# A change to a kernel

A Trainium2 kernel in Tile for eight cores. Each change is traced through the code before it is run; then its result is given, and at the end why.

## The inputs

From the reference program:

~~~python
kernel_name = 'mk_prb_d1_jaxref_r8_8adad0'
~~~

The reference program's inputs, by name, type and shape, before any split over the cores:

~~~text
L0_attn_x: bfloat16 [2, 1024, 256]
L0_attn_Wq_sem: bfloat16 [256, 512]
L0_attn_Wk_sem: bfloat16 [256, 128]
L0_attn_Wq_geo: bfloat16 [256, 512]
L0_attn_Wk_geo: bfloat16 [256, 128]
L0_attn_Wv: bfloat16 [256, 256]
L0_attn_Wo: bfloat16 [1024, 256]
L0_attn_logit_scale: bfloat16 [16]
L0_ffn_router_w: bfloat16 [16, 256]
L0_ffn_expert_bias: bfloat16 [16]
L0_ffn_gate_proj: bfloat16 [16, 256, 224]
L0_ffn_up_proj: bfloat16 [16, 256, 224]
L0_ffn_down_proj: bfloat16 [16, 224, 256]
~~~

## The kernel

This version passes the check below.

~~~python
import numpy as np
import ml_dtypes
from concourse import mybir, bass
BF = mybir.dt.bfloat16
F32 = mybir.dt.float32
AF = mybir.ActivationFunctionType
ALU = mybir.AluOpType
AX = mybir.AxisListType
NEG = -1.0e9
def input_shard_spec():
    return {"L0_attn_x": ("core_a", None, None)}
def _tables():
    p = np.arange(128)
    ident = np.eye(128, dtype=np.float32)
    ind = np.zeros((128, 2, 7), np.float32)
    for t in range(128):
        ind[t, 0, t // 32] = 1 / 64
    for t in range(96):
        ind[t, 1, 4 + t // 32] = 1 / 64
    selg = np.zeros((128, 4, 128), np.float32)
    for hh in range(2):
        for half in range(2):
            for m in range(128):
                selg[half * 64 + (2 * hh + m // 64) * 16 + m % 16, hh * 2 + half, m] = 1
    ms = (np.arange(4)[None] == p[:, None] // 32).astype(np.float32)
    mg = (np.arange(8)[None] == p[:, None] // 16).astype(np.float32)
    mv = np.zeros((128, 4, 8), np.float32)
    for pl in range(4):
        for q in range(128):
            mv[q, pl, 2 * pl + q // 64] = 1
    st1 = np.concatenate([ident, ind.reshape(128, -1), ms, mg], axis=1)
    rep = lambda a, n: np.repeat(a.reshape(128, -1), n, axis=1)
    st2 = np.concatenate([selg.reshape(128, -1), rep(ms, 32), rep(mg, 32), rep(ms, 15), rep(mg, 15), rep(mv, 15)], axis=1)
    inv = 10000.0 ** (-np.arange(16) * 2 / 32.0)
    cs, dm, dynf = [], [], []
    for c in range(4):
        pos0 = 224 * c + np.arange(128)
        pos1 = np.concatenate([224 * c + 128 + np.arange(96), 896 + 32 * c + np.arange(32)])
        pos = np.concatenate([pos0, pos1, 896 + np.arange(128)]).astype(np.float64)
        ang = inv[p % 16][:, None] * pos[None]
        mS = np.full((128, 2, 15), NEG, np.float32)
        vis = np.ones((128, 2), np.float32)
        corr = np.ones((128, 2), np.float32)
        for tt, ps in enumerate((pos0, pos1)):
            for t in range(128):
                for j in range(14):
                    if 64 * j + 63 <= ps[t]:
                        mS[t, tt, j] = 0
                if ps[t] < 63:
                    vis[t, tt] = 0
                    corr[t, tt] = 15.0 / 142.0
        corr[96:, 1] = 0
        mL = np.zeros((128, 143), np.float32)
        mL[:, 14] = NEG
        for r in range(128):
            q = 32 * c + r % 32
            mL[r, 15 + q + 1:] = NEG
        cs.append(np.concatenate([np.cos(ang), np.sin(ang)], axis=1))
        dm.append(np.concatenate([mS.reshape(128, -1), mL], axis=1))
        dynf.append(np.concatenate([vis, corr], axis=1))
    b = ml_dtypes.bfloat16
    return st1.astype(b), st2.astype(b), np.stack(cs).astype(b), np.stack(dm).astype(b), np.stack(dynf).astype(np.float32)
def kernel(tc, ins, outs):
    with (
        tc.sbuf_pool(name="sb", bufs=1) as sb,
        tc.sbuf_pool(name="wk", bufs=3) as wk,
        tc.psum_pool(name="pacc", bufs=1) as pacc,
        tc.psum_pool(name="pgu", bufs=2) as pgu,
        tc.psum_pool(name="pat", bufs=3) as pat,
    ):
        rx = sb.tile([128, 3, 8, 7], BF, name="rx")
        yall = [sb.tile([128, 8, 256], BF, name=f"yall{t}") for t in range(2)]
        with tc.collective(
            replica_groups=[list(range(8))], shared_outs=[rx[:], yall[0][:], yall[1][:]], sems=3
        ) as cc, tc.manual_schedule():
            _body(tc, ins, outs, cc, rx, yall, sb, wk, pacc, pgu, pat)
def _body(tc, ins, outs, cc, rx, yall, sb, wk, pacc, pgu, pat):
    nc = tc.nc
    x = ins["L0_attn_x"]
    names = ("st1", "st2", "cs", "dm", "dynf")
    tabs = dict(zip(names, _tables()))
    T = {n: nc.inline_tensor(a, name="tab_" + n) for n, a in tabs.items()}
    xa = sb.tile([128, 3, 256], BF, name="xa")
    st1 = sb.tile([128, 154], BF, name="st1")
    st2 = sb.tile([128, tabs["st2"].shape[1]], BF, name="st2")
    cst = sb.tile([128, 768], BF, name="cst")
    dm = sb.tile([128, 173], BF, name="dm")
    dynf = sb.tile([128, 4], F32, name="dynf")
    wqs = sb.tile([128, 2, 512], BF, name="wqs")
    wqg = sb.tile([128, 2, 512], BF, name="wqg")
    wks = sb.tile([128, 2, 128], BF, name="wks")
    wkg = sb.tile([128, 2, 128], BF, name="wkg")
    wv = sb.tile([128, 2, 256], BF, name="wv")
    wo = sb.tile([128, 8, 256], BF, name="wo")
    wr = sb.tile([16, 256], BF, name="wr")
    biasb = sb.tile([128, 16], BF, name="biasb")
    lsb = sb.tile([128, 16], BF, name="lsb")
    W = [[sb.tile([128, 2, 4, 224], BF, name=f"w{a}{g}") for g in range(4)] for a in range(2)]
    stg = [[sb.tile([128, 4, 2, 224], BF, name=f"stg{a}{g}") for g in range(4)] for a in range(2)]
    wd = sb.tile([128, 4, 7, 256], BF, name="wd")
    kview = lambda n: ins[n][:, :].rearrange("(p k) n -> p k n", k=2)
    nc.sync.dma_start(out=xa[:, 2], in_=x[0, 896:1024, :])
    nc.scalar.dma_start(out=st1[:], in_=T["st1"][:, :])
    pid = nc.sync.partition_id()
    c224 = nc.sync.snap((pid & 3) * 224)
    nc.scalar.dma_start(out=wkg[:], in_=kview("L0_attn_Wk_geo"))
    nc.sync.dma_start(out=xa[:, 0], in_=x[0, bass.ds(c224, 128), :])
    apid = nc.scalar.partition_id()
    a224 = nc.scalar.snap((apid & 3) * 224)
    c32 = nc.sync.snap((pid & 3) * 32)
    nc.sync.dma_start(out=xa[96:128, 1], in_=x[0, bass.ds(c32 + 896, 32), :])
    nc.scalar.dma_start(out=xa[0:96, 1], in_=x[0, bass.ds(a224 + 128, 96), :])
    nc.sync.dma_start(out=wqg[:], in_=kview("L0_attn_Wq_geo"))
    c = nc.sync.snap(pid & 3)
    dyn = lambda t: t[bass.ds(c, 1), :, :].rearrange("o p n -> p (o n)")
    nc.sync.dma_start(out=wr[:], in_=ins["L0_ffn_router_w"][:, :])
    nc.sync.dma_start(out=cst[:], in_=dyn(T["cs"]))
    def load_gu(g):
        for a, n in enumerate(("L0_ffn_gate_proj", "L0_ffn_up_proj")):
            nc.sync.dma_start(
                out=stg[a][g][:].rearrange("p e k i -> p e (k i)"),
                in_=ins[n][4 * g:4 * g + 4].rearrange("e (p k) i -> p e (k i)", k=2))
    def load_d(g):
        nc.sync.dma_start(
            out=wd[:, g].rearrange("p k d -> p (k d)"),
            in_=ins["L0_ffn_down_proj"][4 * g:4 * g + 4].rearrange("e i d -> (e i d)").rearrange("(p f) -> p f", p=128))
    def relay(eng, a, g):
        eng.tensor_copy(out=W[a][g][:], in_=stg[a][g][:].rearrange("p e k i -> p k e i"))
    nc.sync.dma_start(out=biasb[:], in_=ins["L0_ffn_expert_bias"][:].unsqueeze(0).to_broadcast([128, 16]))
    load_gu(0)
    nc.sync.dma_start(out=wqs[:], in_=kview("L0_attn_Wq_sem"))
    nc.sync.dma_start(out=lsb[:], in_=ins["L0_attn_logit_scale"][:].unsqueeze(0).to_broadcast([128, 16]))
    nc.sync.dma_start(out=wv[:], in_=kview("L0_attn_Wv"))
    nc.sync.dma_start(out=wks[:], in_=kview("L0_attn_Wk_sem"))
    load_d(0)
    ident = st1[:, 0:128]
    ms = st1[:, 142:146]
    mg = st1[:, 146:154]
    ind = st1[:, 128:142].rearrange("p (a b) -> p a b", a=2)
    o = 0
    cut = []
    for n in (512, 128, 256, 60, 120, 480):
        cut.append(st2[:, o:o + n])
        o += n
    selg = cut[0].rearrange("p (a b) -> p a b", a=4)
    mqs, mqg, mks, mkg = cut[1:5]
    mvx = cut[5].rearrange("p (a b) -> p a b", a=4)
    cos = cst[:, 0:384]
    sin = cst[:, 384:768]
    mS = dm[:, 0:30].rearrange("p (a b) -> p a b", a=2)
    mL = dm[:, 30:173]
    vis = dynf[:, 0:2]
    corr = dynf[:, 2:4]
    def at(shape, dt, name):
        return pat.tile(shape, dt, name=name, tag="at")
    ones = sb.tile([128, 256], BF, name="ones")
    mhalf = sb.tile([128, 1], F32, name="mhalf")
    movX = sb.tile([128, 2, 143], BF, name="movX")
    movG = sb.tile([128, 143], BF, name="movG")
    OT = sb.tile([128, 8, 128], BF, name="OT")
    warm = sb.tile([128, 1], F32, name="warm")
    nc.vector.memset(ones[:], 1.0)
    nc.gpsimd.memset(mhalf[:], -0.5)
    nc.vector.memset(movG[:, 14:15], 0.0)
    nc.scalar.activation(out=warm[:], in_=ones[:, 0:1], func=AF.Exp)
    dpid = nc.vector.partition_id()
    boff = nc.vector.snap((dpid & 4) * 7)
    def warm_pe(n):
        pw = at([128, 256], F32, "pwarm")
        for i in range(n):
            nc.tensor.matmul(pw[:], lhsT=ones[:, 0:128], rhs=ones[:], start=True, stop=True)
    warm_pe(15)
    lnrs = sb.tile([128, 1], F32, name="lnrs")
    nc.gpsimd.memset(lnrs[:], float(-0.5 * np.log(32.0)))
    st = sb.tile([128, 3, 6], F32, name="st")
    mvr = sb.tile([128, 3, 2], F32, name="mvr")
    ve = sb.tile([128, 3], F32, name="ve")
    rstd = sb.tile([128, 3], F32, name="rstd")
    negm = sb.tile([128, 3], F32, name="negm")
    xn = sb.tile([128, 3, 256], BF, name="xn")
    def stats(t):
        nc.vector.bn_stats(out=st[:, t], in_=xa[:, t])
        nc.vector.bn_aggr(out=mvr[:, t], in_=st[:, t])
        nc.vector.tensor_scalar(out=ve[:, t:t + 1], in0=mvr[:, t, 1:2], scalar1=1e-5, scalar2=None, op0=ALU.add)
        nc.gpsimd.tensor_tensor(out=rstd[:, t:t + 1], in0=ve[:, t:t + 1], in1=mhalf[:], op=ALU.pow)
        nc.vector.tensor_scalar(out=negm[:, t:t + 1], in0=mvr[:, t, 0:1], scalar1=-1.0, scalar2=None, op0=ALU.mult)
    def norm(t):
        nc.vector.tensor_scalar(out=xn[:, t], in0=xa[:, t], scalar1=negm[:, t:t + 1], scalar2=rstd[:, t:t + 1], op0=ALU.add, op1=ALU.mult)
    wkA = sb.tile([128, 2, 2, 4, 16], BF, name="wkA")
    wkB = sb.tile([128, 2, 2, 4, 16], BF, name="wkB")
    wqP = sb.tile([128, 2, 2, 16, 16], BF, name="wqP")
    stats(2)
    norm(2)
    stats(0)
    stats(1)
    norm(0)
    norm(1)
    for kc in range(2):
        src = wkg[:, kc].rearrange("p (v h f) -> p h v f", v=4, h=2)
        nc.scalar.copy(out=wkA[:, kc], in_=src)
        nc.scalar.mul(out=wkB[:, kc, 0], in_=src[:, 1], mul=-1.0)
        nc.scalar.copy(out=wkB[:, kc, 1], in_=src[:, 0])
    for kc in range(2):
        nc.gpsimd.tensor_copy(out=wqP[:, kc], in_=wqg[:, kc].rearrange("p (v h f) -> p h v f", v=16, h=2))
    pxl = at([128, 2, 128], BF, "pxl")
    for kc in range(2):
        nc.tensor.transpose(pxl[:, kc], xn[:, 2, kc::2], ident)
    nc.scalar.copy(out=movX[:, :, 15:143], in_=pxl[:])
    warm_pe(4)
    xT = sb.tile([128, 2, 256], BF, name="xT")
    pxT = at([128, 2, 256], BF, "pxT")
    for t in range(2):
        for kc in range(2):
            nc.tensor.transpose(pxT[:, kc, 128 * t:128 * t + 128], xa[:, t, kc::2], ident)
    nc.scalar.copy(out=xT[:], in_=pxT[:])
    pwr = at([128, 2, 16], BF, "pwr")
    for kc in range(2):
        nc.tensor.transpose(pwr[:, kc], wr[:, kc::2], ident[0:16, 0:16])
    wrT = sb.tile([128, 2, 16], BF, name="wrT")
    nc.scalar.copy(out=wrT[:], in_=pwr[:])
    xnT = sb.tile([128, 2, 256], BF, name="xnT")
    pxn = at([128, 2, 256], BF, "pxn")
    for t in range(2):
        for kc in range(2):
            nc.tensor.transpose(pxn[:, kc, 128 * t:128 * t + 128], xn[:, t, kc::2], ident)
    nc.scalar.copy(out=xnT[:, 0], in_=pxn[:, 0])
    nc.vector.tensor_copy(out=xnT[:, 1], in_=pxn[:, 1])
    plg = at([128, 3, 16], F32, "plg")
    for t in range(2):
        for kc in range(2):
            nc.tensor.matmul(plg[:, t], lhsT=xT[:, kc, 128 * t:128 * t + 128], rhs=wrT[:, kc], start=(kc == 0), stop=(kc == 1))
    for kc in range(2):
        nc.tensor.matmul(plg[:, 2], lhsT=ones[:, 0:128], rhs=wrT[:, kc], start=(kc == 0), stop=(kc == 1))
    pay = sb.tile([128, 3, 7], BF, name="pay")
    pp = at([128, 2, 8], F32, "pp")
    for kc in range(2):
        for t in range(2):
            nc.tensor.matmul(pp[:, kc, 0:7], lhsT=xn[:, t, kc::2], rhs=ind[:, t], start=(t == 0), stop=(t == 1))
        nc.tensor.matmul(pp[:, kc, 7:8], lhsT=xn[:, 2, kc::2], rhs=ones[:, 0:1], start=True, stop=True)
    nc.scalar.copy(out=pay[:, 0:2], in_=pp[:, :, 0:7])
    nc.scalar.copy(out=movX[:, :, 14], in_=pp[:, :, 7])
    pkA = at([128, 384], F32, "pkA")
    pkB = at([128, 384], F32, "pkB")
    for w, ps in ((wkA, pkA), (wkB, pkB)):
        wf = [w[:, kc].rearrange("p a b f -> p (a b f)") for kc in range(2)]
        for kc in range(2):
            nc.tensor.matmul(ps[:, 0:256], lhsT=wf[kc], rhs=xnT[:, kc], start=(kc == 0), stop=(kc == 1))
        for kc in range(2):
            nc.tensor.matmul(ps[:, 256:384], lhsT=wf[kc], rhs=movX[:, kc, 15:143], start=(kc == 0), stop=(kc == 1))
    cs = sb.tile([128, 16], F32, name="csum")
    nc.vector.tensor_copy(out=cs[:], in_=plg[:, 2])
    lg = sb.tile([128, 2, 16], F32, name="lg")
    mx8 = sb.tile([128, 2, 8], F32, name="mx8")
    for t in range(2):
        nc.vector.scalar_tensor_tensor(out=lg[:, t], in0=cs[:], scalar=negm[:, t:t + 1], in1=plg[:, t], op0=ALU.mult, op1=ALU.add)
    for t in range(2):
        nc.vector.scalar_tensor_tensor(out=lg[:, t], in0=lg[:, t], scalar=rstd[:, t:t + 1], in1=biasb[:], op0=ALU.mult, op1=ALU.add)
    for t in range(2):
        nc.vector.max(out=mx8[:, t], in_=lg[:, t])
    ngt = sb.tile([128, 2, 16], F32, name="ngt")
    keep = sb.tile([128, 2, 16], F32, name="keep")
    nc.vector.tensor_tensor(out=ngt[:], in0=lg[:], in1=mx8[:, :, 0:1].to_broadcast([128, 2, 16]), op=ALU.subtract)
    nc.vector.tensor_tensor(out=keep[:], in0=lg[:], in1=mx8[:, :, 3:4].to_broadcast([128, 2, 16]), op=ALU.is_ge)
    ew = sb.tile([128, 2, 16], F32, name="ew")
    nc.scalar.activation(out=ew[:], in_=ngt[:], func=AF.Exp)
    sc = sb.tile([128, 16], F32, name="sc")
    nc.scalar.activation(out=sc[:], in_=lsb[:], func=AF.Exp, bias=lnrs[:])
    scs = sb.tile([128, 4], F32, name="scs")
    scg = sb.tile([128, 2], F32, name="scg")
    tmps = sb.tile([128, 2, 16], F32, name="tmps")
    def d_scale():
        v4 = tmps[:, 0].rearrange("p (a b) -> p a b", a=4)
        v2 = tmps[:, 1].rearrange("p (a b) -> p a b", a=2)
        nc.vector.tensor_tensor(out=v4, in0=sc[:].rearrange("p (a b) -> p a b", a=4), in1=ms.unsqueeze(1).to_broadcast([128, 4, 4]), op=ALU.mult)
        nc.vector.tensor_tensor(out=v2, in0=sc[:].rearrange("p (a b) -> p a b", a=2), in1=mg.unsqueeze(1).to_broadcast([128, 2, 8]), op=ALU.mult)
        nc.vector.tensor_reduce(out=scs[:], in_=v4, axis=AX.X, op=ALU.add)
        nc.vector.tensor_reduce(out=scg[:], in_=v2, axis=AX.X, op=ALU.add)
    ka = wk.tile([128, 384], F32, name="ka")
    kb = wk.tile([128, 384], F32, name="kb")
    kr = wk.tile([128, 224], F32, name="kr")
    krs = wk.tile([128, 7], F32, name="krs")
    nc.vector.tensor_tensor(out=ka[:], in0=pkA[:], in1=cos, op=ALU.mult)
    nc.vector.tensor_tensor(out=kb[:], in0=pkB[:], in1=sin, op=ALU.mult)
    nc.vector.tensor_tensor(out=kr[:], in0=ka[:, 0:224], in1=kb[:, 0:224], op=ALU.add)
    nc.vector.tensor_reduce(out=krs[:], in_=kr[:].rearrange("p (a b) -> p a b", a=7), axis=AX.X, op=ALU.add)
    nc.vector.tensor_scalar(out=pay[:, 2], in0=krs[:], scalar1=1.0 / 64, scalar2=None, op0=ALU.mult)
    cc.remote_dma_broadcast_einops(rx[:], pay[:], remote_sem=cc.sems[0], repeat="R p k f -> S p k R f")
    cc.wait_inc(cc.sems[0], 16, acquire=[rx[:]])
    for a in range(2):
        nc.gpsimd.memset(stg[a][1][:, 0, 0, 0:1], 0.0)
    nc.gpsimd.memset(dynf[:, 0:1], 0.0)
    nc.gpsimd.memset(OT[:], 0.0)
    nc.vector.tensor_tensor(out=ew[:], in0=ew[:], in1=keep[:], op=ALU.mult)
    wsum = sb.tile([128, 2], F32, name="wsum")
    nc.vector.tensor_reduce(out=wsum[:], in_=ew[:], axis=AX.X, op=ALU.add)
    nc.vector.reciprocal(out=wsum[:], in_=wsum[:])
    wx = sb.tile([128, 2, 16, 32], BF, name="wx")
    nc.vector.tensor_scalar(out=wx[:, 0], in0=ew[:, 0].unsqueeze(2).to_broadcast([128, 16, 32]), scalar1=wsum[:, 0:1], scalar2=None, op0=ALU.mult)
    nc.scalar.activation(out=wx[:, 1], in_=ew[:, 1].unsqueeze(2).to_broadcast([128, 16, 32]), func=AF.Copy, scale=wsum[:, 1:2])
    nc.vector.tensor_tensor(out=movG[:, 15:143], in0=ka[:, 256:384], in1=kb[:, 256:384], op=ALU.add)
    relay(nc.vector, 0, 0)
    relay(nc.vector, 1, 0)
    QS = sb.tile([128, 4, 256], BF, name="QS")
    QX = sb.tile([128, 2, 2, 256], BF, name="QX")
    for half in range(2):
        pq = at([128, 2, 256], F32, "pq")
        for hh in range(2):
            for kc in range(2):
                nc.tensor.matmul(pq[:, hh], lhsT=wqP[:, kc, half, 8 * hh:8 * hh + 8].rearrange("p a f -> p (a f)"), rhs=xnT[:, kc], start=(kc == 0), stop=(kc == 1))
        nc.scalar.copy(out=QX[:, half], in_=pq[:])
    pwb = at([128, 4, 256], BF, "pwb")
    wb = sb.tile([128, 4, 256], BF, name="wb")
    for g in range(4):
        for t in range(2):
            nc.tensor.transpose(pwb[:, g, 128 * t:128 * t + 128], wx[:, t, 4 * g:4 * g + 4].rearrange("p a b -> p (a b)"), ident)
    nc.scalar.copy(out=wb[:, 0:2], in_=pwb[:, 0:2])
    nc.vector.tensor_copy(out=wb[:, 2:4], in_=pwb[:, 2:4])
    for a in range(2):
        pq = at([128, 2, 256], F32, "pq")
        for g in range(2):
            for kc in range(2):
                nc.tensor.matmul(pq[:, g], lhsT=wqs[:, kc, (2 * a + g) * 128:(2 * a + g + 1) * 128], rhs=xnT[:, kc], start=(kc == 0), stop=(kc == 1))
        nc.scalar.copy(out=QS[:, 2 * a:2 * a + 2], in_=pq[:])
    qc = wk.tile([128, 4, 256], BF, name="qc")
    qs = wk.tile([128, 4, 256], BF, name="qs")
    QX4 = QX[:].rearrange("p a b n -> p (a b) n")
    QG = sb.tile([128, 2, 2, 256], BF, name="QG")
    def d_qrope1():
        nc.vector.tensor_tensor(out=qc[:], in0=QX4, in1=cos[:, 0:256].unsqueeze(1).to_broadcast([128, 4, 256]), op=ALU.mult)
    def d_qrope2():
        nc.vector.tensor_tensor(out=qs[:], in0=QX4, in1=sin[:, 0:256].unsqueeze(1).to_broadcast([128, 4, 256]), op=ALU.mult)
    def d_qrope3():
        nc.vector.tensor_tensor(out=QG[:, 0], in0=qc[:, 0:2], in1=qs[:, 2:4], op=ALU.subtract)
        nc.vector.tensor_tensor(out=QG[:, 1], in0=qc[:, 2:4], in1=qs[:, 0:2], op=ALU.add)
    wksR = sb.tile([128, 2, 4, 4, 32], BF, name="wksR")
    wvR = sb.tile([128, 2, 4, 2, 64], BF, name="wvR")
    def p_repk():
        for kc in range(2):
            nc.gpsimd.tensor_copy(out=wksR[:, kc], in_=wks[:, kc].rearrange("p (g d) -> p g d", g=4).unsqueeze(2).to_broadcast([128, 4, 4, 32]))
    def p_repv():
        for kc in range(2):
            nc.gpsimd.tensor_copy(out=wvR[:, kc], in_=wv[:, kc].rearrange("p (g d) -> p g d", g=4).unsqueeze(2).to_broadcast([128, 4, 2, 64]))
    acc = pacc.tile([128, 2, 256], F32, name="acc")
    first = [True]
    def accum(tt, lhsT, rhs, last=False):
        nc.tensor.matmul(acc[:, tt], lhsT=lhsT, rhs=rhs, start=first[0], stop=last, skip_group_check=True)
        first[0] = False
    qmS = sb.tile([128, 4, 4, 32], BF, name="qmS")
    qmG = sb.tile([128, 2, 2, 8, 32], BF, name="qmG")
    KsR = sb.tile([128, 4, 143], BF, name="KsR")
    KgR = sb.tile([128, 4, 143], BF, name="KgR")
    VR = sb.tile([128, 4, 15], BF, name="VR")
    VL = sb.tile([128, 4, 2, 64], BF, name="VL")
    VrT = sb.tile([15, 4, 128], BF, name="VrT")
    Kbs = sb.tile([128, 4, 4, 15], BF, name="Kbs")
    Kbg = sb.tile([128, 4, 8, 15], BF, name="Kbg")
    Vbd = sb.tile([128, 8, 8, 15], BF, name="Vbd")
    VWo = sb.tile([120, 2, 256], BF, name="VWo")
    PT = sb.tile([120, 2, 256], BF, name="PT")
    P = sb.tile([128, 32, 15], BF, name="P")
    def d_qmS():
        nc.vector.tensor_tensor(
            out=qmS[:], in0=QS[:, :, 224:256].unsqueeze(2).to_broadcast([128, 4, 4, 32]),
            in1=mqs.rearrange("p (a b) -> p a b", a=4).unsqueeze(1).to_broadcast([128, 4, 4, 32]), op=ALU.mult)
    def d_qmG():
        for hh in range(2):
            nc.vector.tensor_tensor(
                out=qmG[:, hh], in0=QG[:, :, hh, 224:256].unsqueeze(2).to_broadcast([128, 2, 8, 32]),
                in1=mqg.rearrange("p (a b) -> p a b", a=8).unsqueeze(1).to_broadcast([128, 2, 8, 32]), op=ALU.mult)
    def s_vl():
        pv = at([128, 4, 64], F32, "pv")
        for kc in range(2):
            nc.tensor.matmul(pv[:].rearrange("p a b -> p (a b)"), lhsT=movX[:, kc, 15:143], rhs=wv[:, kc], start=(kc == 0), stop=(kc == 1))
        nc.scalar.copy(out=VL[:], in_=pv[:].unsqueeze(2).to_broadcast([128, 4, 2, 64]))
    def d_pool():
        rxv = rx[:].rearrange("p k r f -> p k (r f)")[:, :, bass.ds(boff, 28)].rearrange("p k (j two) -> p k j two", two=2)
        nc.vector.tensor_tensor(out=movX[:, :, 0:14], in0=rxv[:, 0:2, :, 0], in1=rxv[:, 0:2, :, 1], op=ALU.add)
        nc.vector.tensor_tensor(out=movG[:, 0:14], in0=rxv[:, 2, :, 0], in1=rxv[:, 2, :, 1], op=ALU.add)
    def s_k(a):
        ps = at([128, 2, 143], F32, "pk")
        for g in range(2):
            for kc in range(2):
                nc.tensor.matmul(ps[:, g], lhsT=wksR[:, kc, 2 * a + g].rearrange("p a b -> p (a b)"), rhs=movX[:, kc], start=(kc == 0), stop=(kc == 1))
        for g in range(2):
            nc.scalar.mul(out=KsR[:, 2 * a + g], in_=ps[:, g], mul=scs[:, 2 * a + g:2 * a + g + 1])
    def s_kg(a):
        ps = at([128, 2, 143], F32, "pk")
        for g in range(2):
            nc.tensor.matmul(ps[:, g], lhsT=selg[:, 2 * a + g], rhs=movG[:], start=True, stop=True)
        nc.vector.tensor_scalar(out=KgR[:, 2 * a:2 * a + 2], in0=ps[:], scalar1=scg[:, a:a + 1], scalar2=None, op0=ALU.mult)
    def s_v():
        ps = at([128, 4, 15], F32, "pvr")
        for g in range(4):
            for kc in range(2):
                nc.tensor.matmul(ps[:, g], lhsT=wvR[:, kc, g].rearrange("p a b -> p (a b)"), rhs=movX[:, kc, 0:15], start=(kc == 0), stop=(kc == 1))
        nc.scalar.copy(out=VR[:], in_=ps[:])
    def s_vT():
        pt = at([15, 4, 128], BF, "pvt")
        for g in range(4):
            nc.tensor.transpose(pt[:, g], VR[:, g], ident)
        nc.scalar.copy(out=VrT[:], in_=pt[:])
    def d_bd():
        nc.vector.tensor_tensor(out=Kbs[:], in0=KsR[:, :, 0:15].unsqueeze(2).to_broadcast([128, 4, 4, 15]),
                                in1=mks.rearrange("p (a b) -> p a b", a=4).unsqueeze(1).to_broadcast([128, 4, 4, 15]), op=ALU.mult)
        nc.vector.tensor_tensor(out=Kbg[:], in0=KgR[:, :, 0:15].unsqueeze(2).to_broadcast([128, 4, 8, 15]),
                                in1=mkg.rearrange("p (a b) -> p a b", a=8).unsqueeze(1).to_broadcast([128, 4, 8, 15]), op=ALU.mult)
    def d_vbd():
        for g in range(4):
            nc.vector.tensor_tensor(out=Vbd[:, 2 * g:2 * g + 2], in0=VR[:, g].unsqueeze(1).unsqueeze(1).to_broadcast([128, 2, 8, 15]),
                                    in1=mvx[:, 2 * (g % 2):2 * (g % 2) + 2].rearrange("p a (h j) -> p a h j", j=15), op=ALU.mult)
    def s_vwo():
        ps = at([128, 2, 256], F32, "pvw")
        for hh in range(2):
            for pl in range(4):
                nc.tensor.matmul(ps[0:120, hh], lhsT=Vbd[:, 4 * hh + pl].rearrange("p a b -> p (a b)"), rhs=wo[:, 4 * hh + pl], start=(pl == 0), stop=(pl == 3))
        nc.scalar.copy(out=VWo[:], in_=ps[0:120])
    keepS = {}
    def s_S():
        ps = at([128, 2, 240], F32, "pS")
        keepS["pS"] = ps
        for tt in range(2):
            tk = slice(128 * tt, 128 * tt + 128)
            nc.tensor.matmul(ps[:, tt], lhsT=ident, rhs=mS[:, tt].unsqueeze(1).to_broadcast([128, 16, 15]), start=True, stop=False, skip_group_check=True)
            for g in range(4):
                nc.tensor.matmul(ps[:, tt, 60 * g:60 * g + 60], lhsT=QS[:, g, tk], rhs=Kbs[:, g].rearrange("p a b -> p (a b)"), start=False, stop=False, skip_group_check=True)
            for hh in range(2):
                for half in range(2):
                    nc.tensor.matmul(ps[:, tt, 120 * hh:120 * hh + 120], lhsT=QG[:, half, hh, tk], rhs=Kbg[:, 2 * hh + half].rearrange("p a b -> p (a b)"), start=False, stop=(half == 1), skip_group_check=True)
    th = lambda ap: ap.rearrange("p (t h) -> p t h", t=2)
    nmx = sb.tile([128, 32], F32, name="nmx")
    E = sb.tile([128, 32, 15], F32, name="E")
    Eb = sb.tile([128, 32, 15], BF, name="Eb")
    sm = sb.tile([128, 32], F32, name="sm")
    def d_S1():
        S3 = keepS["pS"][:].rearrange("p t (h j) -> p (t h) j", j=15)
        nc.vector.tensor_reduce(out=nmx[:], in_=S3, axis=AX.X, op=ALU.max, negate=True)
        nc.vector.tensor_tensor(out=th(nmx[:]), in0=th(nmx[:]), in1=vis.unsqueeze(2).to_broadcast([128, 2, 16]), op=ALU.mult)
        for tt in range(2):
            hs_ = slice(16 * tt, 16 * tt + 16)
            nc.vector.scalar_tensor_tensor(out=E[:, hs_], in0=S3[:, hs_], scalar=vis[:, tt:tt + 1], in1=nmx[:, hs_].unsqueeze(2).to_broadcast([128, 16, 15]), op0=ALU.mult, op1=ALU.add)
    def a_S():
        nc.scalar.activation(out=Eb[:], in_=E[:], func=AF.Exp)
    def d_S2():
        nc.vector.tensor_reduce(out=sm[:], in_=Eb[:], axis=AX.X, op=ALU.add)
        nc.vector.reciprocal(out=sm[:], in_=sm[:])
        nc.vector.tensor_tensor(out=th(sm[:]), in0=th(sm[:]), in1=corr.unsqueeze(2).to_broadcast([128, 2, 16]), op=ALU.mult)
        nc.vector.tensor_tensor(out=P[:], in0=Eb[:], in1=sm[:].unsqueeze(2).to_broadcast([128, 32, 15]), op=ALU.mult)
    def s_PT():
        pt = at([120, 2, 2, 128], BF, "pPT")
        for tt in range(2):
            for hh in range(2):
                nc.tensor.transpose(pt[:, hh, tt], P[:, 16 * tt + 8 * hh:16 * tt + 8 * hh + 8].rearrange("p a b -> p (a b)"), ident)
        nc.scalar.copy(out=PT[:], in_=pt[:].rearrange("p a b n -> p a (b n)"))
    def s_att(tt):
        for hh in range(2):
            accum(tt, PT[:, hh, 128 * tt:128 * tt + 128], VWo[:, hh])
    El = sb.tile([128, 4, 143], BF, name="El")
    Pl = sb.tile([128, 4, 143], BF, name="Pl")
    lsum = sb.tile([128, 4], F32, name="lsum")
    lmx = sb.tile([128, 4], F32, name="lmx")
    def s_loc(a):
        ps = at([128, 2, 143], F32, "pSl")
        keepS[a] = ps
        for s in range(2):
            g = 2 * a + s
            nc.tensor.matmul(ps[:, s], lhsT=ident, rhs=mL, start=True, stop=False)
            nc.tensor.matmul(ps[:, s], lhsT=qmS[:, g].rearrange("p a b -> p (a b)"), rhs=KsR[:, g], start=False, stop=False)
            for half in range(2):
                nc.tensor.matmul(ps[:, s], lhsT=qmG[:, a, half, 4 * s:4 * s + 4].rearrange("p a b -> p (a b)"), rhs=KgR[:, 2 * a + half], start=False, stop=(half == 1))
    def d_lmax(a):
        nc.vector.tensor_reduce(out=lmx[:, 2 * a:2 * a + 2], in_=keepS[a][:], axis=AX.X, op=ALU.max, negate=True)
    def a_loc(a):
        for s in range(2):
            g = 2 * a + s
            nc.scalar.activation(out=El[:, g], in_=keepS[a][:, s], func=AF.Exp, bias=lmx[:, g:g + 1], scale=1.0, accum_out=lsum[:, g:g + 1])
    def d_lnorm():
        nc.vector.reciprocal(out=lsum[:], in_=lsum[:])
        for g in range(4):
            nc.vector.tensor_scalar(out=Pl[:, g], in0=El[:, g], scalar1=lsum[:, g:g + 1], scalar2=None, op0=ALU.mult)
    PlT = sb.tile([128, 4, 128], BF, name="PlT")
    PrT = sb.tile([15, 4, 128], BF, name="PrT")
    def s_lT():
        pt = at([128, 2, 4, 128], BF, "plT")
        for g in range(4):
            nc.tensor.transpose(pt[:, 0, g], Pl[:, g, 15:143], ident)
        for g in range(4):
            nc.tensor.transpose(pt[0:15, 1, g], Pl[:, g, 0:15], ident)
        nc.scalar.copy(out=PlT[:], in_=pt[:, 0])
        nc.scalar.copy(out=PrT[:], in_=pt[0:15, 1])
    def s_lO():
        ps = at([128, 4, 128], F32, "plO")
        keepS["lO"] = ps
        for g in range(4):
            nc.tensor.matmul(ps[:, g], lhsT=VL[:, g].rearrange("p a b -> p (a b)"), rhs=PlT[:, g], start=True, stop=False)
            nc.tensor.matmul(ps[:, g], lhsT=VrT[:, g], rhs=PrT[:, g], start=False, stop=True)
    def d_lO():
        ps = keepS["lO"]
        for hpar in range(2):
            rows = slice(64 * hpar, 64 * hpar + 64)
            nc.vector.tensor_copy(
                out=OT[rows, :, 96:128],
                in_=ps[rows].rearrange("p g (l two q) -> p (g l) two q", two=2, q=32)[:, :, hpar])
    def s_lWo():
        for hp in range(8):
            accum(1, OT[:, hp], wo[:, hp])
    def act(u):
        chunks, t0, tn = u
        pg = pgu.tile([128, 512], F32, name="pg", tag="pg")
        pu = pgu.tile([128, 512], F32, name="pu", tag="pu")
        n = len(chunks)
        v3 = lambda ap: ap[:, 0:n * tn].rearrange("p (j n) -> p j n", n=tn)
        for a, ps in enumerate((pg, pu)):
            for j, (g, k) in enumerate(chunks):
                for kc in range(2):
                    nc.tensor.matmul(ps[:, j * tn:(j + 1) * tn], lhsT=W[a][g][:, kc].rearrange("p e i -> p (e i)")[:, k::7], rhs=xnT[:, kc, t0:t0 + tn], start=(kc == 0), stop=(kc == 1))
        s = wk.tile([128, 512], BF, name="s_act", tag="s_act")
        nc.scalar.activation(out=s[:, 0:n * tn], in_=pg[:, 0:n * tn], func=AF.Silu)
        t = wk.tile([128, 512], BF, name="t_act", tag="t_act")
        nc.vector.tensor_tensor(out=t[:, 0:n * tn], in0=pu[:, 0:n * tn], in1=s[:, 0:n * tn], op=ALU.mult)
        h = wk.tile([128, 512], BF, name="h_act", tag="h_act")
        gs = [g for g, k in chunks]
        if gs[0] == gs[-1]:
            wbv = wb[:, gs[0], t0:t0 + tn].unsqueeze(1).to_broadcast([128, n, tn])
        else:
            assert n == 2
            wbv = wb[:, gs[0]:gs[1] + 1, t0:t0 + tn]
        nc.vector.tensor_tensor(out=v3(h), in0=v3(t), in1=wbv, op=ALU.mult)
        return h
    def down(u, h, last=False):
        chunks, t0, tn = u
        for j, (g, k) in enumerate(chunks):
            for q in range(tn // 128):
                tt = t0 // 128 + q
                accum(tt, h[:, j * tn + 128 * q:j * tn + 128 * q + 128], wd[:, g, k], last=(last and j == len(chunks) - 1))
    units = []
    early = [(g, k) for g in range(2) for k in range(7)]
    for i in range(7):
        units.append((early[2 * i:2 * i + 2], 0, 256))
    for tt in range(2):
        for g in (2, 3):
            units.append(([(g, k) for k in range(4)], 128 * tt, 128))
            units.append(([(g, k) for k in range(4, 7)], 128 * tt, 128))
    y = [sb.tile([128, 256], BF, name=f"y{t}") for t in range(2)]
    def finish(tt):
        nc.vector.tensor_tensor(out=y[tt][:], in0=acc[:, tt], in1=xa[:, tt], op=ALU.add)
        cc.remote_dma_broadcast_einops(yall[tt][:], y[tt][:], remote_sem=cc.sems[1 + tt], repeat="R p f -> S p R f")
        cc.wait_inc(cc.sems[1 + tt], 16, acquire=[yall[tt][:]])
        yv = yall[tt]
        out = outs[0]
        for b in range(2):
            ob = out[b, 0:896, :].rearrange("(c q) d -> q c d", q=224)
            if tt == 0:
                nc.sync.dma_start(out=ob[0:128], in_=yv[:, 4 * b:4 * b + 4])
            else:
                nc.sync.dma_start(out=ob[128:224], in_=yv[0:96, 4 * b:4 * b + 4])
                nc.scalar.dma_start(out=out[b, 896:1024, :].rearrange("(c q) d -> q c d", q=32), in_=yv[96:128, 4 * b:4 * b + 4])
    nc.sync.dma_start(out=dynf[:], in_=dyn(T["dynf"]))
    nc.sync.dma_start(out=dm[:], in_=dyn(T["dm"]))
    nc.sync.dma_start(out=st2[:], in_=T["st2"][:, :])
    load_gu(1)
    load_d(1)
    nc.sync.dma_start(out=wo[:], in_=ins["L0_attn_Wo"][:, :].rearrange("(h p) d -> p h d", p=128))
    load_gu(2)
    load_d(2)
    load_gu(3)
    load_d(3)
    def relay_p(g):
        return lambda: (relay(nc.gpsimd, 0, g), relay(nc.gpsimd, 1, g))
    steps = {
        0: [s_vl, p_repk, p_repv, relay_p(1), d_scale],
        1: [d_qrope1, d_qrope2, relay_p(2)],
        2: [d_qrope3, d_qmS, d_qmG, d_pool, relay_p(3)],
        3: [lambda: s_k(0), lambda: s_k(1), s_v, lambda: s_kg(0), lambda: s_kg(1), d_bd],
        4: [s_S, s_vT, d_vbd, d_S1],
        5: [lambda: s_loc(0), lambda: s_loc(1), lambda: d_lmax(0), lambda: d_lmax(1), a_S, lambda: a_loc(0), lambda: a_loc(1), d_S2],
        6: [s_vwo, d_lnorm],
        8: [s_PT, s_lT],
        9: [s_lO, d_lO],
        10: [lambda: s_att(0)],
        13: [lambda: s_att(1)],
        14: [s_lWo],
    }
    hs = {}
    for i, u in enumerate(units):
        hs[i] = act(u)
        for f in steps.get(i, []):
            f()
        if i >= 1:
            down(units[i - 1], hs.pop(i - 1))
        if i == 11:
            finish(0)
    down(units[-1], hs.pop(len(units) - 1), last=True)
    finish(1)
~~~

## The check

Each version is built for the chip and then run in the instruction-level simulator with its race detector on. The run must end, and the outputs must be finite and agree with the reference within bounds. A version can fail by a data race, a semaphore race, a deadlock, NaN or inf, wrong values, a read of memory that it has not written, or a refusal by the build. The simulator fills memory that was never written with NaN and refuses most reads of bytes that still belong to an earlier tile. Tile gives a tile its slot at its first write; tiles of one tag take their slots in the order in which the code first writes them, while other ready work may be reordered; a deadlock over slots is found when the kernel is built.

## Change 1, to the kernel above

~~~diff
--- before.py
+++ after.py
@@ -63,7 +63,7 @@
 def kernel(tc, ins, outs):
     with (
         tc.sbuf_pool(name="sb", bufs=1) as sb,
-        tc.sbuf_pool(name="wk", bufs=3) as wk,
+        tc.sbuf_pool(name="wk", bufs=4) as wk,
         tc.psum_pool(name="pacc", bufs=1) as pacc,
         tc.psum_pool(name="pgu", bufs=2) as pgu,
         tc.psum_pool(name="pat", bufs=3) as pat,
@@ -99,17 +99,17 @@
     stg = [[sb.tile([128, 4, 2, 224], BF, name=f"stg{a}{g}") for g in range(4)] for a in range(2)]
     wd = sb.tile([128, 4, 7, 256], BF, name="wd")
     kview = lambda n: ins[n][:, :].rearrange("(p k) n -> p k n", k=2)
-    nc.sync.dma_start(out=xa[:, 2], in_=x[0, 896:1024, :])
-    nc.scalar.dma_start(out=st1[:], in_=T["st1"][:, :])
     pid = nc.sync.partition_id()
     c224 = nc.sync.snap((pid & 3) * 224)
-    nc.scalar.dma_start(out=wkg[:], in_=kview("L0_attn_Wk_geo"))
-    nc.sync.dma_start(out=xa[:, 0], in_=x[0, bass.ds(c224, 128), :])
     apid = nc.scalar.partition_id()
     a224 = nc.scalar.snap((apid & 3) * 224)
+    nc.sync.dma_start(out=xa[:, 0], in_=x[0, bass.ds(c224, 128), :])
+    nc.scalar.dma_start(out=xa[0:96, 1], in_=x[0, bass.ds(a224 + 128, 96), :])
     c32 = nc.sync.snap((pid & 3) * 32)
     nc.sync.dma_start(out=xa[96:128, 1], in_=x[0, bass.ds(c32 + 896, 32), :])
-    nc.scalar.dma_start(out=xa[0:96, 1], in_=x[0, bass.ds(a224 + 128, 96), :])
+    nc.scalar.dma_start(out=st1[:], in_=T["st1"][:, :])
+    nc.sync.dma_start(out=xa[:, 2], in_=x[0, 896:1024, :])
+    nc.scalar.dma_start(out=wkg[:], in_=kview("L0_attn_Wk_geo"))
     nc.sync.dma_start(out=wqg[:], in_=kview("L0_attn_Wq_geo"))
     c = nc.sync.snap(pid & 3)
     dyn = lambda t: t[bass.ds(c, 1), :, :].rearrange("o p n -> p (o n)")
@@ -130,9 +130,11 @@
     load_gu(0)
     nc.sync.dma_start(out=wqs[:], in_=kview("L0_attn_Wq_sem"))
     nc.sync.dma_start(out=lsb[:], in_=ins["L0_attn_logit_scale"][:].unsqueeze(0).to_broadcast([128, 16]))
+    load_d(0)
     nc.sync.dma_start(out=wv[:], in_=kview("L0_attn_Wv"))
     nc.sync.dma_start(out=wks[:], in_=kview("L0_attn_Wk_sem"))
-    load_d(0)
+    nc.sync.dma_start(out=dynf[:], in_=dyn(T["dynf"]))
+    nc.sync.dma_start(out=dm[:], in_=dyn(T["dm"]))
     ident = st1[:, 0:128]
     ms = st1[:, 142:146]
     mg = st1[:, 146:154]
@@ -161,6 +163,7 @@
     warm = sb.tile([128, 1], F32, name="warm")
     nc.vector.memset(ones[:], 1.0)
     nc.gpsimd.memset(mhalf[:], -0.5)
+    nc.gpsimd.memset(OT[:], 0.0)
     nc.vector.memset(movG[:, 14:15], 0.0)
     nc.scalar.activation(out=warm[:], in_=ones[:, 0:1], func=AF.Exp)
     dpid = nc.vector.partition_id()
@@ -169,7 +172,7 @@
         pw = at([128, 256], F32, "pwarm")
         for i in range(n):
             nc.tensor.matmul(pw[:], lhsT=ones[:, 0:128], rhs=ones[:], start=True, stop=True)
-    warm_pe(15)
+    warm_pe(14)
     lnrs = sb.tile([128, 1], F32, name="lnrs")
     nc.gpsimd.memset(lnrs[:], float(-0.5 * np.log(32.0)))
     st = sb.tile([128, 3, 6], F32, name="st")
@@ -189,30 +192,25 @@
     wkA = sb.tile([128, 2, 2, 4, 16], BF, name="wkA")
     wkB = sb.tile([128, 2, 2, 4, 16], BF, name="wkB")
     wqP = sb.tile([128, 2, 2, 16, 16], BF, name="wqP")
-    stats(2)
-    norm(2)
-    stats(0)
-    stats(1)
-    norm(0)
-    norm(1)
+    for t in range(3):
+        stats(t)
+    for t in range(3):
+        norm(t)
+    for kc in range(2):
+        nc.gpsimd.tensor_copy(out=wqP[:, kc], in_=wqg[:, kc].rearrange("p (v h f) -> p h v f", v=16, h=2))
+    relay(nc.gpsimd, 0, 0)
+    xT = sb.tile([128, 2, 256], BF, name="xT")
+    pxT = at([128, 2, 256], BF, "pxT")
+    for t in range(2):
+        for kc in range(2):
+            nc.tensor.transpose(pxT[:, kc, 128 * t:128 * t + 128], xa[:, t, kc::2], ident)
+    nc.scalar.copy(out=xT[:], in_=pxT[:])
     for kc in range(2):
         src = wkg[:, kc].rearrange("p (v h f) -> p h v f", v=4, h=2)
         nc.scalar.copy(out=wkA[:, kc], in_=src)
         nc.scalar.mul(out=wkB[:, kc, 0], in_=src[:, 1], mul=-1.0)
         nc.scalar.copy(out=wkB[:, kc, 1], in_=src[:, 0])
-    for kc in range(2):
-        nc.gpsimd.tensor_copy(out=wqP[:, kc], in_=wqg[:, kc].rearrange("p (v h f) -> p h v f", v=16, h=2))
-    pxl = at([128, 2, 128], BF, "pxl")
-    for kc in range(2):
-        nc.tensor.transpose(pxl[:, kc], xn[:, 2, kc::2], ident)
-    nc.scalar.copy(out=movX[:, :, 15:143], in_=pxl[:])
-    warm_pe(4)
-    xT = sb.tile([128, 2, 256], BF, name="xT")
-    pxT = at([128, 2, 256], BF, "pxT")
-    for t in range(2):
-        for kc in range(2):
-            nc.tensor.transpose(pxT[:, kc, 128 * t:128 * t + 128], xa[:, t, kc::2], ident)
-    nc.scalar.copy(out=xT[:], in_=pxT[:])
+    warm_pe(3)
     pwr = at([128, 2, 16], BF, "pwr")
     for kc in range(2):
         nc.tensor.transpose(pwr[:, kc], wr[:, kc::2], ident[0:16, 0:16])
@@ -239,14 +237,24 @@
         nc.tensor.matmul(pp[:, kc, 7:8], lhsT=xn[:, 2, kc::2], rhs=ones[:, 0:1], start=True, stop=True)
     nc.scalar.copy(out=pay[:, 0:2], in_=pp[:, :, 0:7])
     nc.scalar.copy(out=movX[:, :, 14], in_=pp[:, :, 7])
-    pkA = at([128, 384], F32, "pkA")
-    pkB = at([128, 384], F32, "pkB")
-    for w, ps in ((wkA, pkA), (wkB, pkB)):
-        wf = [w[:, kc].rearrange("p a b f -> p (a b f)") for kc in range(2)]
-        for kc in range(2):
-            nc.tensor.matmul(ps[:, 0:256], lhsT=wf[kc], rhs=xnT[:, kc], start=(kc == 0), stop=(kc == 1))
-        for kc in range(2):
-            nc.tensor.matmul(ps[:, 256:384], lhsT=wf[kc], rhs=movX[:, kc, 15:143], start=(kc == 0), stop=(kc == 1))
+    wkf = [[w[:, kc].rearrange("p a b f -> p (a b f)") for kc in range(2)] for w in (wkA, wkB)]
+    pk = at([128, 2, 256], F32, "pkAB")
+    for a in range(2):
+        for kc in range(2):
+            nc.tensor.matmul(pk[:, a], lhsT=wkf[a][kc], rhs=xnT[:, kc], start=(kc == 0), stop=(kc == 1))
+    def s_kloc():
+        pxl = at([128, 2, 128], BF, "pxl")
+        for kc in range(2):
+            nc.tensor.transpose(pxl[:, kc], xn[:, 2, kc::2], ident)
+        nc.scalar.copy(out=movX[:, :, 15:143], in_=pxl[:])
+    def s_kloc2():
+        ps = at([128, 2, 128], F32, "pkL")
+        for a in range(2):
+            for kc in range(2):
+                nc.tensor.matmul(ps[:, a], lhsT=wkf[a][kc], rhs=movX[:, kc, 15:143], start=(kc == 0), stop=(kc == 1))
+        kl = wk.tile([128, 2, 128], F32, name="kl")
+        nc.vector.tensor_tensor(out=kl[:], in0=ps[:], in1=cst[:].rearrange("p (a n) -> p a n", a=2)[:, :, 256:384], op=ALU.mult)
+        nc.vector.tensor_tensor(out=movG[:, 15:143], in0=kl[:, 0], in1=kl[:, 1], op=ALU.add)
     cs = sb.tile([128, 16], F32, name="csum")
     nc.vector.tensor_copy(out=cs[:], in_=plg[:, 2])
     lg = sb.tile([128, 2, 16], F32, name="lg")
@@ -275,31 +283,21 @@
         nc.vector.tensor_tensor(out=v2, in0=sc[:].rearrange("p (a b) -> p a b", a=2), in1=mg.unsqueeze(1).to_broadcast([128, 2, 8]), op=ALU.mult)
         nc.vector.tensor_reduce(out=scs[:], in_=v4, axis=AX.X, op=ALU.add)
         nc.vector.tensor_reduce(out=scg[:], in_=v2, axis=AX.X, op=ALU.add)
-    ka = wk.tile([128, 384], F32, name="ka")
-    kb = wk.tile([128, 384], F32, name="kb")
-    kr = wk.tile([128, 224], F32, name="kr")
+    ka = wk.tile([128, 2, 224], F32, name="ka")
     krs = wk.tile([128, 7], F32, name="krs")
-    nc.vector.tensor_tensor(out=ka[:], in0=pkA[:], in1=cos, op=ALU.mult)
-    nc.vector.tensor_tensor(out=kb[:], in0=pkB[:], in1=sin, op=ALU.mult)
-    nc.vector.tensor_tensor(out=kr[:], in0=ka[:, 0:224], in1=kb[:, 0:224], op=ALU.add)
-    nc.vector.tensor_reduce(out=krs[:], in_=kr[:].rearrange("p (a b) -> p a b", a=7), axis=AX.X, op=ALU.add)
+    nc.vector.tensor_tensor(out=ka[:], in0=pk[:, :, 0:224], in1=cst[:].rearrange("p (a n) -> p a n", a=2)[:, :, 0:224], op=ALU.mult)
+    nc.vector.tensor_reduce(out=krs[:], in_=ka[:].rearrange("p two (a b) -> p a two b", a=7), axis=AX.XY, op=ALU.add)
     nc.vector.tensor_scalar(out=pay[:, 2], in0=krs[:], scalar1=1.0 / 64, scalar2=None, op0=ALU.mult)
     cc.remote_dma_broadcast_einops(rx[:], pay[:], remote_sem=cc.sems[0], repeat="R p k f -> S p k R f")
     cc.wait_inc(cc.sems[0], 16, acquire=[rx[:]])
-    for a in range(2):
-        nc.gpsimd.memset(stg[a][1][:, 0, 0, 0:1], 0.0)
-    nc.gpsimd.memset(dynf[:, 0:1], 0.0)
-    nc.gpsimd.memset(OT[:], 0.0)
+    nc.vector.memset(stg[1][1][:, 0, 0, 0:1], 0.0)
     nc.vector.tensor_tensor(out=ew[:], in0=ew[:], in1=keep[:], op=ALU.mult)
     wsum = sb.tile([128, 2], F32, name="wsum")
     nc.vector.tensor_reduce(out=wsum[:], in_=ew[:], axis=AX.X, op=ALU.add)
     nc.vector.reciprocal(out=wsum[:], in_=wsum[:])
+    relay(nc.vector, 1, 0)
     wx = sb.tile([128, 2, 16, 32], BF, name="wx")
     nc.vector.tensor_scalar(out=wx[:, 0], in0=ew[:, 0].unsqueeze(2).to_broadcast([128, 16, 32]), scalar1=wsum[:, 0:1], scalar2=None, op0=ALU.mult)
-    nc.scalar.activation(out=wx[:, 1], in_=ew[:, 1].unsqueeze(2).to_broadcast([128, 16, 32]), func=AF.Copy, scale=wsum[:, 1:2])
-    nc.vector.tensor_tensor(out=movG[:, 15:143], in0=ka[:, 256:384], in1=kb[:, 256:384], op=ALU.add)
-    relay(nc.vector, 0, 0)
-    relay(nc.vector, 1, 0)
     QS = sb.tile([128, 4, 256], BF, name="QS")
     QX = sb.tile([128, 2, 2, 256], BF, name="QX")
     for half in range(2):
@@ -308,14 +306,16 @@
             for kc in range(2):
                 nc.tensor.matmul(pq[:, hh], lhsT=wqP[:, kc, half, 8 * hh:8 * hh + 8].rearrange("p a f -> p (a f)"), rhs=xnT[:, kc], start=(kc == 0), stop=(kc == 1))
         nc.scalar.copy(out=QX[:, half], in_=pq[:])
-    pwb = at([128, 4, 256], BF, "pwb")
+    nc.scalar.activation(out=wx[:, 1], in_=ew[:, 1].unsqueeze(2).to_broadcast([128, 16, 32]), func=AF.Copy, scale=wsum[:, 1:2])
     wb = sb.tile([128, 4, 256], BF, name="wb")
-    for g in range(4):
-        for t in range(2):
-            nc.tensor.transpose(pwb[:, g, 128 * t:128 * t + 128], wx[:, t, 4 * g:4 * g + 4].rearrange("p a b -> p (a b)"), ident)
-    nc.scalar.copy(out=wb[:, 0:2], in_=pwb[:, 0:2])
-    nc.vector.tensor_copy(out=wb[:, 2:4], in_=pwb[:, 2:4])
-    for a in range(2):
+    def s_wb():
+        pwb = at([128, 4, 256], BF, "pwb")
+        for g in range(4):
+            for t in range(2):
+                nc.tensor.transpose(pwb[:, g, 128 * t:128 * t + 128], wx[:, t, 4 * g:4 * g + 4].rearrange("p a b -> p (a b)"), ident)
+        nc.vector.tensor_copy(out=wb[:, 0:2], in_=pwb[:, 0:2])
+        nc.scalar.copy(out=wb[:, 2:4], in_=pwb[:, 2:4])
+    def s_qsem(a):
         pq = at([128, 2, 256], F32, "pq")
         for g in range(2):
             for kc in range(2):
@@ -503,8 +503,9 @@
     def s_lWo():
         for hp in range(8):
             accum(1, OT[:, hp], wo[:, hp])
-    def act(u):
-        chunks, t0, tn = u
+    hs = {}
+    def act(u_id):
+        chunks, t0, tn = units[u_id]
         pg = pgu.tile([128, 512], F32, name="pg", tag="pg")
         pu = pgu.tile([128, 512], F32, name="pu", tag="pu")
         n = len(chunks)
@@ -513,6 +514,7 @@
             for j, (g, k) in enumerate(chunks):
                 for kc in range(2):
                     nc.tensor.matmul(ps[:, j * tn:(j + 1) * tn], lhsT=W[a][g][:, kc].rearrange("p e i -> p (e i)")[:, k::7], rhs=xnT[:, kc, t0:t0 + tn], start=(kc == 0), stop=(kc == 1))
+        yield
         s = wk.tile([128, 512], BF, name="s_act", tag="s_act")
         nc.scalar.activation(out=s[:, 0:n * tn], in_=pg[:, 0:n * tn], func=AF.Silu)
         t = wk.tile([128, 512], BF, name="t_act", tag="t_act")
@@ -525,7 +527,7 @@
             assert n == 2
             wbv = wb[:, gs[0]:gs[1] + 1, t0:t0 + tn]
         nc.vector.tensor_tensor(out=v3(h), in0=v3(t), in1=wbv, op=ALU.mult)
-        return h
+        hs[u_id] = h
     def down(u, h, last=False):
         chunks, t0, tn = u
         for j, (g, k) in enumerate(chunks):
@@ -554,40 +556,44 @@
             else:
                 nc.sync.dma_start(out=ob[128:224], in_=yv[0:96, 4 * b:4 * b + 4])
                 nc.scalar.dma_start(out=out[b, 896:1024, :].rearrange("(c q) d -> q c d", q=32), in_=yv[96:128, 4 * b:4 * b + 4])
-    nc.sync.dma_start(out=dynf[:], in_=dyn(T["dynf"]))
-    nc.sync.dma_start(out=dm[:], in_=dyn(T["dm"]))
+    load_gu(1)
     nc.sync.dma_start(out=st2[:], in_=T["st2"][:, :])
-    load_gu(1)
     load_d(1)
     nc.sync.dma_start(out=wo[:], in_=ins["L0_attn_Wo"][:, :].rearrange("(h p) d -> p h d", p=128))
     load_gu(2)
     load_d(2)
     load_gu(3)
     load_d(3)
+    mid = {0: [s_wb]}
+    steps = {
+        0: [lambda: s_qsem(0), lambda: s_qsem(1), s_kloc, p_repk, p_repv, d_scale],
+        1: [s_kloc2, s_vl, d_qrope1, d_qrope2, lambda: relay_p(1)],
+        2: [d_pool, lambda: s_k(0), lambda: s_k(1), s_v, d_qrope3, lambda: s_kg(0), lambda: s_kg(1), lambda: relay_p(2)],
+        3: [d_bd, d_qmS, d_qmG, s_S, s_vT, d_S1, lambda: relay_p(3)],
+        4: [lambda: s_loc(0), lambda: s_loc(1), lambda: d_lmax(0), lambda: d_lmax(1), a_S, lambda: a_loc(0), lambda: a_loc(1), d_S2, d_vbd],
+        5: [s_vwo, d_lnorm],
+        7: [s_PT, s_lT],
+        8: [s_lO, d_lO],
+        9: [lambda: s_att(0)],
+        13: [lambda: s_att(1), s_lWo],
+    }
     def relay_p(g):
-        return lambda: (relay(nc.gpsimd, 0, g), relay(nc.gpsimd, 1, g))
-    steps = {
-        0: [s_vl, p_repk, p_repv, relay_p(1), d_scale],
-        1: [d_qrope1, d_qrope2, relay_p(2)],
-        2: [d_qrope3, d_qmS, d_qmG, d_pool, relay_p(3)],
-        3: [lambda: s_k(0), lambda: s_k(1), s_v, lambda: s_kg(0), lambda: s_kg(1), d_bd],
-        4: [s_S, s_vT, d_vbd, d_S1],
-        5: [lambda: s_loc(0), lambda: s_loc(1), lambda: d_lmax(0), lambda: d_lmax(1), a_S, lambda: a_loc(0), lambda: a_loc(1), d_S2],
-        6: [s_vwo, d_lnorm],
-        8: [s_PT, s_lT],
-        9: [s_lO, d_lO],
-        10: [lambda: s_att(0)],
-        13: [lambda: s_att(1)],
-        14: [s_lWo],
-    }
-    hs = {}
-    for i, u in enumerate(units):
-        hs[i] = act(u)
+        relay(nc.gpsimd, 0, g)
+        relay(nc.gpsimd, 1, g)
+    LAG = 2
+    n = len(units)
+    for i in range(n):
+        run = act(i)
+        next(run)
+        for f in mid.get(i, []):
+            f()
+        next(run, None)
         for f in steps.get(i, []):
             f()
-        if i >= 1:
-            down(units[i - 1], hs.pop(i - 1))
-        if i == 11:
+        if i >= LAG:
+            down(units[i - LAG], hs.pop(i - LAG))
+        if i == 10 + LAG:
             finish(0)
-    down(units[-1], hs.pop(len(units) - 1), last=True)
+    for i in range(n - LAG, n):
+        down(units[i], hs.pop(i), last=(i == n - 1))
     finish(1)
~~~

### Trace

1. Hunks in order.
- `wk` goes from `bufs=3` to `bufs=4`.
- The loads of `xa`, `st1`, `wkg` are reordered on the sync and scalar queues; `load_d(0)`, `dynf`, `dm` move earlier.
- `OT` memset moves up; `warm_pe` counts become 14 and 3.
- `stats`/`norm` run as two loops; `wqP` copies and `relay(nc.gpsimd, 0, 0)` follow; `pxT` precedes the `wkA`/`wkB` copies.
- `pkA`, `pkB` become `pk` [128,2,256] plus `s_kloc` and `s_kloc2`.
- `ka` becomes [128,2,224], `kb` and `kr` go, `krs` is reduced with `AX.XY`.
- Memsets after the first wait shrink to one on `stg[1][1]`; `relay(nc.vector, 1, 0)` and the `wx[:, 1]` write move.
- `pwb` becomes `s_wb`; the semantic Q loop becomes `s_qsem(a)`.
- `act` becomes a generator that fills `hs`; late loads are reordered.
- `steps`, `mid`, `LAG = 2` and the `finish(0)` index are new.

2. Space. Per partition, `wk` held ka 1536, kb 1536, kr 896, krs 28, qc and qs 2048 each, and three act tags of 1024: 11164 × 3 = 33492 bytes. It now holds ka 1792, krs 28, kl 1024, 4096 and 3072: 10012 × 4 = 40048 before padding. The growth is about 6.5 KB. The large `sb` items are W 28672, stg 28672, wd 14336 and yall 8192; the remaining tiles are mostly 4 KB or less. This is under the roughly 208 KiB that the Trainium skill's SBUF page gives. PSUM remains 1 + 2×2 + 3 = 8 banks.

3. Early loads. Does an address register reach the wrong engine? `c224`, `c32` and `c` are sync snaps used by sync DMAs; `a224` is a scalar snap used by a scalar DMA. `dyn` is defined before the moved `dynf` and `dm` loads, and `c` is not rebound in `_body`. Both old loads are deleted, so each table is loaded once. The three `xa[:, 1]`/`xa[:, 0]` regions still total 128 partitions per slot.

4. Removed memsets. Did they supply values? `stg[a][1][:, 0, 0, 0:1]` and `dynf[:, 0:1]` were overwritten by later DMAs, so they served only as an order point. `load_gu(1)` still fills both stage tiles, and the remaining vector memset on `stg[1][1]` is a tracked write before that DMA. `OT` is still zeroed in full before `d_lO` writes columns 96:128; the tile exists at the new place.

5. K pooling. `pk[:, a]` spans 256 fp32, so both halves fill one 2 KiB bank. Group a=0 runs kc=0 with start and kc=1 with stop before a=1 begins. The second start clears bits, not data, as the Trainium skill's PSUM page states, so half 0 stands. `ka[:, 0] = pkA*cos[0:224]` and `ka[:, 1] = pkB*sin[0:224]`, because `cst` splits as (2, 384). The view `p two (a b) -> p a two b` is [128,7,2,32]; reducing the last two axes gives [128,7] in fp32, equal to the old add and reduce. Only one tensor input is in PSUM, so the one-PSUM-input rule is met.

6. Local K. `movX[:, :, 15:143]` is now written by `s_kloc` in step 0. Its readers are `s_kloc2` (step 1, first), `s_vl` (step 1, second) and `s_k` (step 2). Column 14 is written before the loop, and 0:14 by `d_pool`, first in step 2. `s_v` reads 0:15 after these. `kl` multiplies by cos and sin columns 256:384, and the sum fills `movG[:, 15:143]` before `s_kg`. Column 14 of `movG` keeps its memset. No unwritten column is read.

7. Tag `at`, three slots. Can a live tile block a later first write? Before the loop, `plg`, `pp`, `pk` follow each other. `pp` is read at once, `plg` by the logits code, `pk` by `ka`. The next tile, `pq`, is first written after all of those reads in code order, and in any case `pp` is free. `pS` stays live over `pvt` only; two `pSl` tiles stay live with nothing allocated until `a_loc(1)`. `pxl`, `pkL`, `pwb` and the others are read within their own functions, except `plO`, which `d_lO` reads right after `s_lO`. The maximum is three live, so no cycle arises.

8. Two engines on a bank. `s_wb` reads `pwb` by vector (0:2) and scalar (2:4). Colliding reads of one bank and quadrant are an error on the chip per the PSUM page. Both are accesses to one tile by two engines, for which Tile orders same-bank pairs. The same tracking covers `finish(0)` reading `acc[:, 0]` beside later PE writes.

9. Generator and lag. `next(run)` issues unit i's gate and up matmuls; then `mid`; `next(run, None)` runs Silu through `h` and sets `hs[i]`. At i=0, `s_wb` writes all of `wb` before `wbv` is read, and `wx[:, 0]`, `wx[:, 1]` are written before the loop. `pg` of unit 1 starts after unit 0's readers are issued, with two slots.
At i=2 `down(0)` is the first accumulate and carries start for the bank; tt=1 then finds clear bits and overwrites. Live h at i=7 are 5, 6, 7, under four slots. At i=14 `down(12)` runs, then the tail does 13 and 14, the latter with `last`. Each of the 15 units is popped once.

10. Is `finish(0)` late enough? tt=0 contributions come from units 0–10 and `s_att(0)` at step 9. At i=12 `down(10)` precedes `finish(0)`. For tt=1, `s_att(1)` and `s_lWo` at step 13 precede `finish(1)`.

11. Step order, name by name.
- Step 1 `d_qrope1/2` read `QX`, written before the loop; step 2 `d_qrope3` gives `QG`; step 3 `d_qmG` and `s_S` read it.
- `d_bd` follows `s_k` and `s_kg`. `scs` and `scg` come from `d_scale` in step 0.
- `VR` (step 2) precedes `s_vT` (3) and `d_vbd` (4); `Vbd` precedes `s_vwo` (5).
- `a_S` follows `d_S1`, `d_S2` follows `a_S`, and `s_PT` is at 7. `Pl` (5) precedes `s_lT` (7), and `VL` and `VrT` precede `s_lO` (8).
- `QS` comes from `s_qsem` in step 0. No old function is missing from the table.

12. Weights. `W[0][0]` is filled on GpSimd and `W[1][0]` on vector before unit 0. W group 1 is first read in unit 3 (chunk (1,0)), after `relay_p(1)` in step 1; groups 2 and 3 are read from units 7 and 9, after steps 2 and 3. `relay_p` is defined after `steps` but called through lambdas, after its definition. GpSimd touches only SBUF in these copies.

13. Exchange. `pay[:, 0:2]` and `pay[:, 2]` are both written before the broadcast. Semaphore 0 still waits for 16 once and semaphores 1 and 2 once each, with `rx` and `yall` acquired as before. How the builder places the wait is not printed, but the pairs are unchanged. `rx` is read in `d_pool` after the acquire.

14. Weighing. No fault was found. The riskiest new access is the unit-0 read of `wb`, closed by `for f in mid.get(i, [])` standing between the two `next` calls; next is `finish(0)`, closed by `i == 10 + LAG`. The forecast is a pass, with residual doubt in unprinted builder checks on the two-axis reduction and in the scheduling.

Verdict before the run: it passes the check (chance of passing: 88 in 100).

### Result

The version passed the check.

## Why change 1 passed

A near version read memory that it had not written, or went out of bounds:

~~~text
concourse.bass_interp.WorkerFailure: Worker process crashed during simulation: 1 (exit code 1), 2 (exit code 1), 3 (exit code 1), 4 (exit code 1), 5 (exit code 1), 6 (exit code 1), 7 (exit code 1), 8 (exit code 1)
Worker 1 raised RuntimeError: Attempt to read data for sbuf tensor wb_335 (id: 77) accessed memory that's uninitialized
(The other workers' errors are in this exception's `raised`, and on stderr.)
~~~

From that version to this one:

~~~diff
--- before.py
+++ after.py
@@ -565,6 +565,7 @@
     load_gu(3)
     load_d(3)
+    mid = {0: [s_wb]}
     steps = {
-        0: [s_wb, lambda: s_qsem(0), lambda: s_qsem(1), s_kloc, p_repk, p_repv, d_scale],
+        0: [lambda: s_qsem(0), lambda: s_qsem(1), s_kloc, p_repk, p_repv, d_scale],
         1: [s_kloc2, s_vl, d_qrope1, d_qrope2, lambda: relay_p(1)],
         2: [d_pool, lambda: s_k(0), lambda: s_k(1), s_v, d_qrope3, lambda: s_kg(0), lambda: s_kg(1), lambda: relay_p(2)],
@@ -583,6 +584,9 @@
     n = len(units)
     for i in range(n):
-        for _ in act(i):
-            pass
+        run = act(i)
+        next(run)
+        for f in mid.get(i, []):
+            f()
+        next(run, None)
         for f in steps.get(i, []):
             f()
~~~

The easiest place to break was `wb`. The change turns the eager transposes and copies into `s_wb`, while `act(0)` itself reads `wb`: for unit 0, chunks (0,0) and (0,1), it takes `wb[:, gs[0], t0:t0 + tn]` in the multiply that makes `h`. The write must therefore stand in the code before that multiply, not merely before the next unit.

In the passing version it does. The bare `yield` splits `act` after the gate and up matmuls; `next(run)` stops there, `for f in mid.get(i, []):` runs `s_wb`, which copies all four groups, and only `next(run, None)` issues the multiply.

The near version ran `for _ in act(i): pass`, so unit 0 ran through to `h`, and `s_wb` came afterwards as first entry of `steps[0]`. Tile draws dependencies from accesses in code order, so that early read had no writer to wait for. The message, "sbuf tensor wb_335 ... uninitialized", names exactly this tile, and the `mid` and loop lines are the ones that differ. The other moved producers (`movX`, `movG`, `QS`, `dynf`) are written before their readers in code order. Rule: a vector multiply's read of a tile, as of `wb` here, needs an earlier write to that tile in program order; it comes from the message and the code.

On a chip. No chip run of this version is shown, and a pass in the simulator leaves that open.

The trace in hindsight. The forecast was right. Step 9 decided it, and step 14 named the same `wb` read as riskiest. Step 7 says "two `pSl` tiles stay live with nothing allocated until `a_loc(1)`"; that holds, since step 4 of the table lists no other `at` tile there. Step 12 holds as well: "groups 2 and 3 are read from units 7 and 9". Units 7 to 10 are tt=0 with g=2 twice, then g=3 twice, so 7 and 9 are right, and "group 1 is first read in unit 3 (chunk (1,0))" also holds, as `early[6:8]` is (0,6),(1,0). The pass settles, for the simulator, the doubt over `AX.XY` and scheduling; step 13 rested on unprinted wait placement.

To carry over. When an inline producer is moved into a deferred step function, check that the step is called before the first consumer in code order, including a consumer inside the same unit's own body.
